# A change to a kernel

A Trainium2 kernel in raw Bass. Each change is traced through the code before it is run; then its result is given, and at the end why.

## The inputs

The reference program's inputs, by name, type and shape:

~~~text
x: float32 [3125, 256]
src: int32 [50000]
dst: int32 [50000]
edge_weight: float32 [50000]
L0_gnn_W: float32 [4, 256, 64]
L0_gnn_a_src: float32 [4, 64, 1]
L0_gnn_a_dst: float32 [4, 64, 1]
L0_mix_W_qkv: float32 [256, 384]
L0_mix_W_out: float32 [128, 256]
L0_mix_b_out: float32 [256]
L0_ffn_attention_mask: float32 [8, 1, 1, 128]
L0_ffn_wr: float32 [256, 1]
L0_ffn_br: float32 [1]
L0_ffn_w1: float32 [256, 1024]
L0_ffn_b1: float32 [1024]
L0_ffn_w2: float32 [1024, 256]
L0_ffn_b2: float32 [256]
~~~

## The kernel

This version passes the check below. Parts that the changes do not touch are left out, as marked.

~~~python
from contextlib import ExitStack
import numpy as np
import concourse.bass as bass
from concourse import mybir
P = 128
F32 = mybir.dt.float32
BF16 = mybir.dt.bfloat16
I32 = mybir.dt.int32
U16 = mybir.dt.uint16
ALU = mybir.AluOpType
ACT = mybir.ActivationFunctionType
AX = mybir.AxisListType
HEADS, OUT_F = 4, 64
MIX_HEADS, DIM_HEAD = 4, 32
NEG_SLOPE, LN_EPS, DEN_EPS = 0.2, 1e-5, 1e-10
LOWEST = -3.0e38
TILES = 4
RING = 4
LISTS = 8
BODY = 5
def gps_layer(nc, x_in, src_in, dst_in, ew_in, gw_in, gas_in, gad_in, wqkv_in, wout_in, bout_in,
              wr_in, br_in, w1_in, b1_in, w2_in, b2_in, out):
    N, D = x_in.shape
    E = src_in.shape[0]
    NB = -(-N // P)
    REST = N - (NB - 1) * P
    HF = HEADS * OUT_F
    ROW = HF + HEADS
    QK = MIX_HEADS * DIM_HEAD
    ADV = HEADS + QK
    HW = ROW + ADV
    FF = w1_in.shape[1]
    FC = FF // P
    KC = D // P
    GE = TILES * P
    NG = -(-E // GE)
    EREST = E - (NG - 1) * GE
    PAD = GE - EREST
    PREST = EREST // TILES
    LOOPS = NG // LISTS
    KSEL = max(1, int(0.5 * N))
    KK = KSEL - 1 if KSEL > 1 else 1
    assert EREST % TILES == 0 and D == HF == 256 and NB % BODY == 0 and QK == P
    htab = nc.dram_tensor("htab", (NB * P, ROW), F32, kind="Internal").ap()
    dstu_d = nc.dram_tensor("dstu_d", (NG, GE), U16, kind="Internal").ap()
    dstm_d = nc.dram_tensor("dstm_d", (NG * GE,), I32, kind="Internal").ap()
    meta_d = nc.dram_tensor("meta_d", (NG, 3), I32, kind="Internal").ap()
    low_d = nc.dram_tensor("low_d", (NG, 1), I32, kind="Internal").ap()
    w_d = nc.dram_tensor("w_d", (NB, P), F32, kind="Internal").ap()
    with ExitStack() as ctx:
        def sb(name, shape, dt=F32):
            return ctx.enter_context(nc.sbuf_tensor(name, shape, dt))
        def sem(name):
            return ctx.enter_context(nc.semaphore(name))
        ps = ctx.enter_context(nc.psum_tensor("ps", [P, 8, 512], F32))
        x = sb("x", [P, NB, D])
        acc = sb("acc", [P, NB, ROW])
        kq = sb("kq", [P, 2, NB * P])
# ... lines 59 to 79 left out
        iota = sb("iota", [P, P])
# ... lines 81 to 103 left out
        G = sb("G", [P, RING, TILES, ROW])
# ... lines 105 to 108 left out
        msg = sb("msg", [P, 2, TILES, ROW])
        oh = sb("oh", [P, 2, TILES, P])
        ohT = sb("ohT", [P, 2, GE], BF16)
        et = sb("et", [P, 2, 17])
# ... lines 113 to 116 left out
        negR = sb("negR", [P, 2])
# ... lines 118 to 126 left out
        ctxT = sb("ctxT", [P, P])
        C2 = sb("C2", [P, D])
        rden = sb("rden", [P, 2, NB, HEADS])
        wtok = sb("wtok", [P, NB])
        wprod = sb("wprod", [P, D])
# ... lines 132 to 138 left out
        rank = sb("rank", [P, NB])
        wrow = kq[:, 0, :]
        junk = kq[:, 1, :]
        wtT = sb("wtT", [NB, P])
        S = {}
        for name in ("constants_ready y_weighted gelu_table masks_ready k_padding_zero wqkv_loaded "
                     "block_iota_ready kmax_of_batch sp_go gp_go dve_go act_go deviation_ready b_out_loaded "
                     "w_loaded late_weights_loaded a_loaded w_times_a w_a_ready stats_ready mean_var_ready "
                     "rstd_ready xn_ready xn_turned xnT_ready h_projected rows_staged attn_dst_v_taken "
                     "kq_projected kq_taken b_out_added dst_loaded table_steps tables_stored ranges_loaded "
                     "last_dst_loaded padding_loaded attn_dst_split kmax_steps k_exp ksum_steps ek_turned "
                     "ek_taken context_summed context_taken c2_multiplied c2_taken mix_multiplied mix_added "
                     "edge_max logit_sum logit_leaky logit_weighted max_turned running_max max_spread "
                     "max_copied exp_ready messages_ready columns_last columns_block attn_dst_last "
                     "attn_dst_block onehot_last onehot_block summed_last summed_block added_last added_block "
                     "added_first sums_split factor_last factor_block factor_first max_kept_first "
                     "max_kept_last max_kept_block final_factors denominator_steps x1_steps weight_ready "
                     "weights_turned weights_taken weights_stored weights_spread counted rank_steps xn2_added "
                     "xn2_ready xn2_turned xn2T_ready hidden_ready gelu_ready y_ready y_taken out_staged "
                     "split_steps acc_zeroed").split():
            S[name] = sem("s_" + name)
        s_x = [sem(f"ld_x{i}") for i in range(NB // BODY)]
        s_tab = [sem(f"s_tab{i}") for i in range(BODY)]
        s_list = [sem(f"s_list{i}") for i in range(LISTS)]
        s_g = [sem(f"gathered{i}") for i in range(RING)]
        s_out = [sem(f"s_out{i}") for i in range(4)]
        FIRST_BATCHES = ((0, 1), (1, BODY - 1))
        TURN_BANKS, MIX_BANKS = (3, 4, 6), (3, 4, 6, 7)
        WT_AT = 6
        DLP = 12
        block = ctx.enter_context(nc.Block())
        def groups(step, peeled=True):
            def run(eng):
                for q in range(LISTS if peeled else 0):
                    step(q, q)
                with eng.Fori(1, LOOPS - 1):
                    for q in range(LISTS):
                        step(None, q)
                for g in range((LOOPS - 1) * LISTS, NG):
                    step(g, g % LISTS)
            return run
        numbers = iter(range(1000))
        def registers(eng, *values):
            made = []
            for v in values:
                made.append(eng.alloc_register(name=f"r{next(numbers)}"))
                eng.reg_mov(made[-1], v)
            return made
        def load_ranges(eng, regs, cursor, slot):
            eng.load([r for k in range(2) for r in regs[slot + k]], meta[0:1, bass.ds(eng.snap(cursor, min_val=0, max_val=NG // 2 - 1) * 6, 6)])
            eng.reg_add(cursor, cursor, 1)
        def blocks_of(eng, regs, slot):
            return tuple(eng.snap(r, min_val=0, max_val=NB - 1) for r in regs[slot])
        @block.sync
        def _(sp):
            with nc.allow_non_contiguous_dma(reason="weights, edge columns"):
                full = (NG - 1) * GE
                def load_tokens(i):
                    lo = i * BODY
                    if i < NB // BODY - 1:
                        sp.dma_start(x[:, lo:lo + BODY, :], x_in[lo * P:(lo + BODY) * P, :].rearrange("(b p) c -> p b c", p=P)).then_inc(s_x[i], 16)
                    else:
                        sp.dma_start(x[:, lo:NB - 1, :], x_in[lo * P:(NB - 1) * P, :].rearrange("(b p) c -> p b c", p=P)).then_inc(s_x[i], 16)
                        sp.wait_ge(S["constants_ready"], 1)
                        sp.dma_start(x[0:REST, NB - 1, :], x_in[(NB - 1) * P:N, :]).then_inc(s_x[i], 16)
                load_tokens(0)
                for kc in range(KC):
                    sp.dma_start(wbig[:, kc, 0:HF].rearrange("k (h o) -> k h o", h=HEADS),
                                 gw_in[:, kc * P:(kc + 1) * P, :].rearrange("h k o -> k h o")).then_inc(S["w_loaded"], 16)
                for which, array in enumerate((gas_in, gad_in)):
                    sp.dma_start(avec[:, which, :], array.rearrange("(a h) o b -> a (h o b)", a=1).to_broadcast([P, HF])).then_inc(S["a_loaded"], 16)
                for kc in range(KC):
                    sp.dma_start(wbig[:, kc, HW - QK:HW], wqkv_in[kc * P:(kc + 1) * P, 2 * QK:3 * QK]).then_inc(S["wqkv_loaded"], 16)
                    sp.dma_start(wqk[:, kc, :], wqkv_in[kc * P:(kc + 1) * P, 0:2 * QK]).then_inc(S["wqkv_loaded"], 16)
                load_tokens(1)
                sp.dma_start(boutb[:, :], bout_in.rearrange("(a d) -> a d", a=1).to_broadcast([P, D])).then_inc(S["b_out_loaded"], 16)
                sp.dma_start(dl[0:NG - 1, :], dst_in[0:full].rearrange("(g j) -> g j", j=GE)).then_inc(S["dst_loaded"], 16)
                sp.dma_start(dl[NG - 1:NG, 0:EREST], dst_in[full:E].rearrange("(g j) -> g j", g=1)).then_inc(S["dst_loaded"], 16)
# ... lines 217 to 227 left out
                sp.dma_start(meta[:, :], meta_d.rearrange("(a g) c -> a (g c)", a=1)).then_inc(S["ranges_loaded"], 16)
                sp.dma_start(low[:, :], low_d.rearrange("(a g) c -> a (g c)", a=1).to_broadcast([P, NG])).then_inc(S["ranges_loaded"], 16)
                sp.wait_ge(S["tables_stored"], 80)
                sp.dma_start(dlast[0:PREST, :], dst_in[full:E].rearrange("(p k) -> p k", k=TILES)).then_inc(S["last_dst_loaded"], 16)
                def store_rows(t):
                    sp.wait_ge(S["rows_staged"], t + 1)
                    sp.dma_start(htab[t * P:(t + 1) * P, :], hst[:, t % BODY, :]).then_inc(s_tab[t % BODY], 16)
                m, row = registers(sp, 4, 0)
                def step(g, q):
                    if g is None or g >= LISTS:
                        sp.wait_ge(S["onehot_last"], m)
                        sp.sem_inc(S["sp_go"], 1)
                        sp.reg_add(m, m, 1)
                    r = sp.snap(row, min_val=0, max_val=NG - 2) if g is None else g
                    last = g == NG - 1
                    sp.dma_start(dstb[:, q, :], dstu_d[bass.ds(r, 1), :].to_broadcast([P, GE])).then_inc(s_list[q], 16)
                    sp.dma_start(dmr[:, q, :], dstm_d[bass.ds(r * GE, GE)].rearrange("(p k) -> p k", k=TILES)).then_inc(s_list[q], 16)
                    for tile, array in ((srcr, src_in), (wtr, ew_in), (dcr, dst_in)):
                        if last:
                            sp.dma_start(tile[0:PREST, q, :], array[full:E].rearrange("(p k) -> p k", k=TILES)).then_inc(s_list[q], 16)
                            sp.dma_start(tile[PREST:P, q, :], array[E - PAD:E].rearrange("(p k) -> p k", k=TILES)).then_inc(S["padding_loaded"], 16)
                        else:
                            sp.dma_start(tile[:, q, :], array[bass.ds(r * GE, GE)].rearrange("(p k) -> p k", k=TILES)).then_inc(s_list[q], 16)
                    sp.reg_add(row, row, 1)
                loads = [(wout[:, :], wout_in),
                         (b2b[:, :], b2_in.rearrange("(a d) -> a d", a=1).to_broadcast([P, D])),
                         (wrb[:, :], wr_in.rearrange("d (a b) -> a (d b)", a=1).to_broadcast([P, D])),
                         (brb[:, :], br_in.rearrange("(a b) -> a b", a=1).to_broadcast([P, 1])),
                         (b1r[:, :], b1_in.rearrange("(c k) -> c k", k=P))]
                loads += [(w1[:, c, :], w1_in[c * P:(c + 1) * P, :]) for c in range(KC)]
# ... lines 258 to 267 left out
                sp.wait_ge(S["weights_stored"], 16)
                sp.dma_start(wrow, w_d.rearrange("(a b) p -> a (b p)", a=1).to_broadcast([P, NB * P])).then_inc(S["weights_spread"], 16)
                for t in range(NB):
                    rows = P if t < NB - 1 else REST
# ... lines 272 to 276 left out
        def _(gp):
            gp.memset(x[:, NB - 1, :], 0.0).then_inc(S["constants_ready"], 1)
            gp.memset(dlast[:, :], -1).then_inc(S["constants_ready"], 1)
            gp.memset(neg1[:, :], -1).then_inc(S["constants_ready"], 1)
            gp.iota(iota[:, :], [[1, P]], base=0, channel_multiplier=0, allow_small_or_imprecise_dtypes=True).then_inc(S["constants_ready"], 1)
            gp.iota(part[:, :], [[0, 1]], base=0, channel_multiplier=1, allow_small_or_imprecise_dtypes=True).then_inc(S["constants_ready"], 1)
            gp.iota(nodeid[:, :], [[P, NB]], base=0, channel_multiplier=1, allow_small_or_imprecise_dtypes=True).then_inc(S["constants_ready"], 1)
            gp.iota(blkbase[:, :], [[P, NB]], base=0, channel_multiplier=0, allow_small_or_imprecise_dtypes=True).then_inc(S["constants_ready"], 1)
            gp.memset(eps[:, :], LN_EPS).then_inc(S["constants_ready"], 1)
            gp.memset(ones[:, :], 1.0).then_inc(S["constants_ready"], 1)
            gp.memset(zrow[:, :], 0.0).then_inc(S["constants_ready"], 1)
            gp.memset(et[:, :, :], LOWEST).then_inc(S["constants_ready"], 1)
            gp.memset(Rlast[:, :], LOWEST).then_inc(S["constants_ready"], 1)
            gp.memset(fsc[:, :], 0.0).then_inc(S["constants_ready"], 1)
            gp.memset(ctxT[:, :], 0.0).then_inc(S["constants_ready"], 1)
            gp.memset(acc[:, :, :], 0.0).then_inc(S["acc_zeroed"], 1)
            for name, c in dict(attn_dst_last=1, logit_sum=1, logit_leaky=1, logit_weighted=1, edge_max=1, max_turned=2, running_max=2,
                                exp_ready=3, max_spread=3, max_copied=3, messages_ready=3, onehot_last=3, summed_last=4, factor_last=4,
                                max_kept_last=4, added_last=5, columns_block=1, attn_dst_block=1, onehot_block=1, summed_block=1,
                                added_block=1, factor_block=1, max_kept_block=1, added_first=1, factor_first=1, max_kept_first=1,
                                sums_split=2).items():
                gp.sem_inc(S[name], c)
            gp.wait_ge(S["b_out_loaded"], 16)
            for t in range(NB):
                if t == NB - BODY:
                    gp.wait_ge(S["tables_stored"], 80)
                    gp.tensor_tensor(iotab, iota[:, :].unsqueeze(1).to_broadcast([P, NB, P]), blkbase[:, :].unsqueeze(2).to_broadcast([P, NB, P]), ALU.add).then_inc(S["block_iota_ready"], 1)
                gp.wait_ge(S["xn_ready"], t + 1)
                gp.tensor_tensor(x[:, t, :], x[:, t, :], boutb[:, :], ALU.add).then_inc(S["b_out_added"], 1)
            for j in range(BODY):
                gp.wait_ge(s_tab[j], 16 * (NB // BODY))
            n, lists = registers(gp, 4, 0)
            def step(g, q):
                if q == 0:
                    gp.reg_add(lists, lists, 16 * 5)
                if g == NG - 1:
                    gp.wait_ge(S["padding_loaded"], 48)
                gp.wait_ge(s_list[q], lists)
                gp.sem_inc(S["gp_go"], 1)
                if g is None or g >= RING:
                    gp.wait_ge(S["messages_ready"], n)
                    gp.sem_inc(S["gp_go"], 1)
                    gp.reg_add(n, n, 1)
                for k in range(TILES):
                    gp.indirect_dma_start(G[:, q % RING, k, :], None, htab, bass.IndirectOffsetOnAxis(ap=srcr[:, q, k:k + 1], axis=0)).then_inc(s_g[q % RING], 16)
            groups(step)(gp)
            for t in range(NB):
                gp.wait_ge(S["xn2_ready"], t + 1)
                gp.tensor_tensor(x[:, t, :], x[:, t, :], acc[:, t, 0:D], ALU.add).then_inc(S["xn2_added"], 1)
            for t in range(NB):
                gp.wait_ge(S["y_taken"], t + 1)
# ... lines 328 to 332 left out
                gp.wait_ge(S["y_weighted"], t + 1)
                gp.tensor_tensor(ob[:, t % 4, :], ob[:, t % 4, :], x[:, t, :], ALU.add).then_inc(S["out_staged"], 1)
        @block.tensor
        def _(pe):
# ... lines 337 to 373 left out
            def add_dst(p, b, columns):
                for k in range(TILES):
                    for j in range(3):
                        m = pe.matmul(ps[:, p, 4 * k:4 * k + 4], ohT[:, columns, k:GE:TILES], ad3[:, bass.ds(b, 1), j, :].rearrange("p a h -> p (a h)"),
                                      start=False, stop=False, skip_group_check=True)
                return m
            def expand(q, ready):
                first, _, last = blocks_of(pe, regs, q)
                p = q % 2
                pe.matmul(ps[:, p, 0:16], zrow[:, 0:P], zrow[:, 0:16], start=True, stop=False, skip_group_check=True)
                with pe.If(first < last):
                    with pe.Fori(first, last) as b:
                        pe.reg_add(expanded, expanded, 1)
                        pe.wait_ge(S["columns_block"], expanded)
                        add_dst(p, b, 1).then_inc(S["attn_dst_block"], 1)
                pe.wait_ge(S["columns_last"], ready)
                add_dst(p, last, 0).then_inc(S["attn_dst_last"], 1)
            def turn(q, ready):
                pe.wait_ge(S["edge_max"], ready)
                pe.transpose(ps[0:1, 2, 0:P], rm[:, q % 2:q % 2 + 1], ident[:, :]).then_inc(S["max_turned"], 1)
            def spread(q, ready):
                pe.wait_ge(S["running_max"], ready)
                if ready is n:
                    pe.wait_ge(S["exp_ready"], n)
                pe.matmul(ps[:, 5, 0:1], ones[:, :], rg[:, q % 2:q % 2 + 1], start=True, stop=True).then_inc(S["max_spread"], 1)
            def add_messages(p, tiles=range(TILES)):
                for k in tiles:
                    m = pe.matmul(ps[:, 3 + p, 0:ROW], oh[:, p, k, :], msg[:, p, k, :], start=(k == 0), stop=(k == TILES - 1))
                return m
            def sums(q, between):
                _, start, last = blocks_of(pe, regs, q)
                p = q % 2
                pe.wait_ge(S["messages_ready"], n)
                pe.wait_ge(S["added_last"], n)
                with pe.If(start < last):
                    with pe.Fori(start, last) as b:
                        pe.wait_ge(S["added_block"], visited)
                        pe.reg_add(visited, visited, 1)
                        pe.wait_ge(S["onehot_block"], visited)
                        add_messages(p).then_inc(S["summed_block"], 1)
                pe.wait_ge(S["added_block"], visited)
                pe.wait_ge(S["onehot_last"], n)
                add_messages(p, [0])
                between()
                add_messages(p, range(1, TILES)).then_inc(S["summed_last"], 1)
            load_ranges(pe, regs, cursor, 0)
            load_ranges(pe, regs, cursor, 2)
            expand(0, 1)
            for t in range(NB + 2):
# ... lines 423 to 426 left out
                if t < NB:
# ... lines 428 to 430 left out
                    if t >= 3:
                        pe.wait_ge(S["ek_taken"], t - 2)
                    pe.transpose(ps[:, TURN_BANKS[t % 3], 0:P], kq[:, 0, t * P:(t + 1) * P], ident[:, :]).then_inc(S["ek_turned"], 1)
                if t >= 2:
                    u = t - 2
                    pe.wait_ge(S["ek_taken"], u + 1)
                    pe.matmul(ps[:, 7, 0:P], adv[:, u, HEADS:ADV], ekt[:, u % BODY, :], start=(u == 0), stop=(u == NB - 1)).then_inc(S["context_summed"], 1)
            spread(0, 3)
            turn(1, 3)
            expand(2, 3)
            pe.wait_ge(S["context_taken"], MIX_HEADS)
            pe.wait_ge(S["late_weights_loaded"], 16 * 9)
            pe.matmul(ps[:, 6, 0:D], ctxT[:, :], wout[:, :], start=True, stop=True).then_inc(S["c2_multiplied"], 1)
            pe.wait_ge(S["c2_taken"], 1)
            for t in range(NB):
                if t >= 4:
                    pe.wait_ge(S["mix_added"], t - 3)
                pe.matmul(ps[:, MIX_BANKS[t % 4], 0:D], kq[:, 1, t * P:(t + 1) * P], C2[:, :], start=True, stop=True).then_inc(S["mix_multiplied"], 1)
            pe.wait_ge(S["mix_added"], NB)
            def step(g, q):
                sums(q, lambda: spread(q + 1, n) if g is None or g + 1 < NG else None)
                if q % 2 == 1 and (g is None or g + 3 < NG):
                    load_ranges(pe, regs, cursor, (q + 3) % LISTS)
                if g is None or g + 2 < NG:
                    turn(q + 2, n)
                if g is None or g + 3 < NG:
                    expand((q + 3) % LISTS, n)
                pe.reg_add(n, n, 1)
            groups(step)(pe)
            def turn_tokens(t):
                pe.wait_ge(S["xn2_ready"], t + 1)
                if t >= 2:
                    pe.wait_ge(S["xn2T_ready"], t - 1)
                for kc in range(KC):
                    m = pe.transpose(ps[:, t % 2, kc * P:(kc + 1) * P], acc[:, t, kc * P:(kc + 1) * P], ident[:, :])
                m.then_inc(S["xn2_turned"], 1)
            def up(t):
                pe.wait_ge(S["xn2T_ready"], t + 1)
                for half in range(2):
                    if t >= 1:
                        pe.wait_ge(S["gelu_ready"], 2 * t - 1 + half)
                    for c in range(half * FC // 2, (half + 1) * FC // 2):
                        for kc in range(KC):
                            m = pe.matmul(ps[:, 2 + half, (c % 4) * P:(c % 4 + 1) * P], w1[:, kc, c * P:(c + 1) * P], xnT[:, t % BODY, kc, :],
                                          start=(kc == 0), stop=(kc == KC - 1))
                    m.then_inc(S["hidden_ready"], 1)
            def down(t):
                pe.wait_ge(S["gelu_ready"], 2 * t + 1)
                if t == 2:
                    pe.wait_ge(S["c2_taken"], 2)
                if t >= 3:
                    pe.wait_ge(S["y_taken"], t - 2)
                for c in range(FC):
                    if c == FC // 2:
                        pe.wait_ge(S["gelu_ready"], 2 * t + 2)
                    m = pe.matmul(ps[:, 4 + t % 3, 0:D], hT[:, t % 2, c, :], w2[:, c, :], start=(c == 0), stop=(c == FC - 1))
                m.then_inc(S["y_ready"], 1)
# ... lines 488 to 500 left out
        def _(act):
            act.wait_ge(S["constants_ready"], 15)
            def deviation(base, n, mvs):
                act.wait_ge(S["mean_var_ready"], mvs)
                act.activation(sd[:, base:base + n], mv[:, base:base + n, 1:2].rearrange("p a b -> p (a b)"), ACT.Sqrt, bias=eps[:, 0:1]).then_inc(S["deviation_ready"], 1)
            def evacuate_kq(t):
                act.wait_ge(S["kq_projected"], t + 1)
                act.activation(kq[:, :, t * P:(t + 1) * P], ps[:, 4 + t % 2, 0:2 * P].rearrange("p (c n) -> p c n", c=2), ACT.Copy).then_inc(S["kq_taken"], 1)
            deviation(0, BODY, BODY)
            for t in range(NB):
# ... lines 511 to 521 left out
            def exponentiate(i):
                lo, hi = i * BODY * P, min((i + 1) * BODY * P, N)
                act.activation(kq[:, 0, lo:hi], kq[:, 0, lo:hi], ACT.Exp, bias=kmax[:, 1:2], accum_out=ksums[:, i:i + 1]).then_inc(S["k_exp"], 1)
            act.wait_ge(S["kmax_steps"], 2)
            exponentiate(0)
            exponentiate(1)
            for t in range(NB):
# ... lines 529 to 531 left out
                if t >= BODY:
                    act.wait_ge(S["context_summed"], t - BODY + 1)
                act.activation(ekt[:, t % BODY, :], ps[:, TURN_BANKS[t % 3], 0:P], ACT.Copy).then_inc(S["ek_taken"], 1)
            act.wait_ge(S["ranges_loaded"], 32)
            n, n3, n5, copies, cursor, blocks, joined = registers(act, 4, 3, 5, 5, 0, 1, 1)
            regs = [registers(act, 0, 0, 0) for _ in range(LISTS)]
            def rescale(f, p, b, done, count, fdone):
                act.sem_inc(S["act_go"], 1)
                act.activation(f[:, p:p + 1], Rlast[:, bass.ds(b, 1)], ACT.Exp, bias=negR[:, p:p + 1]).then_inc(S[done], 1)
                act.wait_ge(S[done], count)
                act.sem_inc(S["act_go"], 1)
                act.activation(Rlast[:, bass.ds(b, 1)], Rsb[:, p:p + 1], ACT.Copy).then_inc(S[fdone], 1)
            def split_sums(q):
                first, start, _ = blocks_of(act, regs, q)
                with act.If(first < start):
                    act.wait_ge(S["summed_last"], n)
                    act.sem_inc(S["act_go"], 1)
                    before = act.snap(n, min_val=5, max_val=NG + 4) - 5
                    for half in range(2):
                        act.activation(parts[:, half, :], ps[:, 3 + q % 2, 0:ROW], ACT.Copy, scale=mask[:, half, bass.ds(before, 1)]).then_inc(S["sums_split"], 1)
            def step(g, q):
                p = q % 2
                if q % 2 == 0:
                    load_ranges(act, regs, cursor, q)
                first, start, last = blocks_of(act, regs, q)
                act.wait_ge(S["max_spread"], n)
                act.activation(negR[:, p:p + 1], ps[:, 5, 0:1], ACT.Copy, scale=-1.0).then_inc(S["max_copied"], 1)
                act.activation(Rsb[:, p:p + 1], ps[:, 5, 0:1], ACT.Copy).then_inc(S["max_copied"], 1)
                act.wait_ge(S["summed_last"], n3)
                act.wait_ge(S["max_copied"], copies)
                act.activation(msg[:, p, :, HF:ROW], et[:, p, 0:16].rearrange("p (k h) -> p k h", k=TILES), ACT.Exp, bias=negR[:, p:p + 1]).then_inc(S["exp_ready"], 1)
                act.wait_ge(S["added_last"], n)
                act.wait_ge(S["max_kept_last"], n)
                act.wait_ge(S["max_kept_first"], joined)
                act.sem_inc(S["act_go"], 1)
                if g != 0:
                    split_sums((q - 1) % LISTS)
                with act.If(start < last):
                    with act.Fori(start, last) as b:
                        act.wait_ge(S["added_block"], blocks)
                        act.wait_ge(S["max_kept_block"], blocks)
                        act.reg_add(blocks, blocks, 1)
                        rescale(fsc, p, b, "factor_block", blocks, "max_kept_block")
                with act.If(first < start):
                    act.reg_add(joined, joined, 1)
                    rescale(fscM, p, first, "factor_first", joined, "max_kept_first")
                act.wait_ge(S["added_block"], blocks)
                act.wait_ge(S["max_kept_block"], blocks)
                act.wait_ge(S["max_kept_first"], joined)
                rescale(fsc, p, last, "factor_last", n5, "max_kept_last")
                for r, by in ((n, 1), (n3, 1), (n5, 1), (copies, 2)):
                    act.reg_add(r, r, by)
            act.wait_ge(S["masks_ready"], 2)
            groups(step)(act)
            act.wait_ge(S["added_last"], n)
            split_sums((NG - 1) % LISTS)
            act.wait_ge(S["max_kept_last"], n)
            act.wait_ge(S["max_kept_block"], blocks)
            act.wait_ge(S["max_kept_first"], joined)
            act.activation(Fin[:, :], Rlast[:, :], ACT.Exp, bias=negR[:, (NG - 1) % 2:(NG - 1) % 2 + 1]).then_inc(S["final_factors"], 1)
            act.wait_ge(S["c2_multiplied"], 2)
            act.activation(b1[:, :], ps[:, 6, 0:FC], ACT.Copy).then_inc(S["c2_taken"], 1)
            def take_tokens(t):
                act.wait_ge(S["xn2_turned"], t + 1)
                if t >= BODY:
                    act.wait_ge(S["hidden_ready"], 2 * (t - BODY + 1))
                act.activation(xnT[:, t % BODY, :, :], ps[:, t % 2, 0:D].rearrange("p (c n) -> p c n", c=KC), ACT.Copy).then_inc(S["xn2T_ready"], 1)
            for base, n in FIRST_BATCHES:
                deviation(base, n, NB + base + n)
                if base == 0:
                    take_tokens(0)
            act.activation(negR[:, 0:1], eps[:, 0:1], ACT.Gelu_apprx_tanh).then_inc(S["gelu_table"], 1)
            for t in range(NB):
                if t + 1 < NB:
# ... lines 606 to 608 left out
                for half in range(2):
                    act.wait_ge(S["hidden_ready"], 2 * t + 1 + half)
                    for c in range(half * FC // 2, (half + 1) * FC // 2):
                        m = act.activation(hT[:, t % 2, c, :], ps[:, 2 + half, (c % 4) * P:(c % 4 + 1) * P], ACT.Gelu_apprx_tanh, bias=b1[:, c:c + 1])
                    m.then_inc(S["gelu_ready"], 1)
                if t == BODY - 2:
# ... lines 615 to 619 left out
        def _(dve):
            dve.wait_ge(S["constants_ready"], 14)
            dve.tensor_scalar(ident[:, :], iota[:, :], part[:, 0:1], None, ALU.is_equal).then_inc(S["constants_ready"], 1)
            dve.tensor_scalar(tri[:, :], iota[:, :], part[:, 0:1], None, ALU.is_lt)
            def statistics(base, n, st0):
                for j in range(n):
                    dve.bn_stats(stats[:, j, :], x[:, base + j, :]).then_inc(S["stats_ready"], 1)
                dve.wait_ge(S["stats_ready"], st0 + n)
                for j in range(n):
                    dve.bn_aggr(mv[:, base + j, :], stats[:, j, :]).then_inc(S["mean_var_ready"], 1)
            def invert(base, n, k):
                dve.wait_ge(S["deviation_ready"], k)
                dve.reciprocal(rstd[:, base:base + n], sd[:, base:base + n]).then_inc(S["rstd_ready"], 1)
                dve.wait_ge(S["rstd_ready"], k)
            def normed(t):
                return dve.tensor_scalar(xn[:, t % BODY, :], x[:, t, :], mv[:, t, 0:1], rstd[:, t:t + 1], ALU.subtract, ALU.mult)
            def evacuate_h(t):
                dve.wait_ge(S["h_projected"], t + 1)
                if t >= BODY:
                    dve.wait_ge(s_tab[t % BODY], 16 * (t // BODY))
                dve.tensor_copy(hst[:, t % BODY, :], ps[:, 2 + t % 2, 0:ROW]).then_inc(S["rows_staged"], 1)
                dve.tensor_copy(adv[:, t, :], ps[:, 2 + t % 2, ROW:HW]).then_inc(S["attn_dst_v_taken"], 1)
            dve.wait_ge(s_x[0], 16)
            statistics(0, BODY, 0)
            dve.wait_ge(S["a_loaded"], 32)
            dve.wait_ge(S["w_loaded"], 32)
            for s in range(2):
                dve.tensor_tensor(aprod[:, s, :, :], wbig[:, :, 0:HF], avec[:, s:s + 1, :].to_broadcast([P, KC, HF]), ALU.mult).then_inc(S["w_times_a"], 1)
            dve.wait_ge(S["w_times_a"], 2)
            for s in range(2):
# ... lines 650 to 654 left out
            def one_block_statistics(t):
                if t % BODY == 0:
                    dve.wait_ge(s_x[t // BODY], 16 if t < NB - BODY else 32)
                    dve.wait_ge(S["mean_var_ready"], t)
                dve.bn_stats(stats[:, t % BODY, :], x[:, t, :]).then_inc(S["stats_ready"], 1)
                if t % BODY == BODY - 1:
                    dve.wait_ge(S["stats_ready"], t + 1)
                    for j in range(BODY):
                        dve.bn_aggr(mv[:, t + 1 - BODY + j, :], stats[:, j, :]).then_inc(S["mean_var_ready"], 1)
# ... lines 664 to 666 left out
            for t in range(NB):
# ... lines 668 to 702 left out
                if j == BODY - 1:
                    dve.wait_ge(S["kq_taken"], t + 1)
                    dve.tensor_reduce(kmaxs[:, i:i + 1], kq[:, 0, i * BODY * P:min((t + 1) * P, N)], AX.X, ALU.max).then_inc(S["kmax_of_batch"], 1)
            dve.wait_ge(S["kmax_of_batch"], NB // BODY)
            dve.tensor_reduce(kmax[:, 0:1], kmaxs[:, :], AX.X, ALU.max).then_inc(S["kmax_steps"], 1)
            dve.wait_ge(S["kmax_steps"], 1)
            dve.tensor_scalar(kmax[:, 1:2], kmax[:, 0:1], -1.0, None, ALU.mult).then_inc(S["kmax_steps"], 1)
            dve.memset(kq[:, 0, N:NB * P], 0.0).then_inc(S["k_padding_zero"], 1)
            dve.wait_ge(S["attn_dst_v_taken"], NB)
            dve.tensor_copy(ad3[:, :, 0, :], adv[:, :, 0:HEADS]).then_inc(S["split_steps"], 1)
            dve.wait_ge(S["split_steps"], 1)
            dve.tensor_tensor(adr[:, :, 0, :], adv[:, :, 0:HEADS], ad3[:, :, 0, :], ALU.subtract).then_inc(S["split_steps"], 1)
            dve.wait_ge(S["split_steps"], 2)
            dve.tensor_copy(ad3[:, :, 1, :], adr[:, :, 0, :]).then_inc(S["split_steps"], 1)
            dve.wait_ge(S["split_steps"], 3)
            dve.tensor_tensor(adr[:, :, 1, :], adr[:, :, 0, :], ad3[:, :, 1, :], ALU.subtract).then_inc(S["split_steps"], 1)
            dve.wait_ge(S["split_steps"], 4)
            dve.tensor_copy(ad3[:, :, 2, :], adr[:, :, 1, :]).then_inc(S["attn_dst_split"], 1)
            dve.wait_ge(S["ranges_loaded"], 32)
            dve.wait_ge(S["acc_zeroed"], 1)
            dve.tensor_scalar(mask[:, 0, :], low[:, :], part[:, 0:1], None, ALU.is_le).then_inc(S["masks_ready"], 1)
            dve.tensor_scalar(mask[:, 1, :], low[:, :], part[:, 0:1], None, ALU.is_gt).then_inc(S["masks_ready"], 1)
# ... lines 725 to 727 left out
                def of_last():
                    dve.tensor_scalar(ohT[:, 0, :], dstb[:, q, :], nodeid[:, bass.ds(last, 1)], None, ALU.is_equal).then_inc(S["columns_last"], 1)
# ... lines 730 to 746 left out
            def look_up(q):
                if q % 2 == 0:
                    load_ranges(dve, regs, cursor, q)
                if q == 0:
                    dve.reg_add(lists, lists, 16 * 5)
            def logits(q, ready, g=None):
                p = q % 2
                e = et[:, p, 0:16]
                e16 = e.rearrange("p (k h) -> p k h", k=TILES)
                def add():
                    if q % RING == 0:
                        dve.reg_add(rows, rows, 16 * TILES)
                    dve.wait_ge(s_g[q % RING], rows)
                    if g == NG - 1:
                        dve.wait_ge(S["padding_loaded"], 48)
                    dve.wait_ge(S["attn_dst_last"], ready)
                    dve.tensor_tensor(e16, ps[:, p, 0:16].rearrange("p (k h) -> p k h", k=TILES), G[:, q % RING, :, HF:ROW], ALU.add).then_inc(S["logit_sum"], 1)
                def leak():
                    dve.wait_ge(S["logit_sum"], ready)
                    dve.scalar_tensor_tensor(out=e, in0=e, scalar=NEG_SLOPE, in1=e, op0=ALU.mult, op1=ALU.max).then_inc(S["logit_leaky"], 1)
                def weight():
                    dve.wait_ge(S["logit_leaky"], ready)
                    dve.tensor_tensor(e16, e16, wtr[:, q, :].unsqueeze(2).to_broadcast([P, TILES, HEADS]), ALU.mult).then_inc(S["logit_weighted"], 1)
                def reduce():
                    dve.wait_ge(S["logit_weighted"], ready)
                    dve.tensor_reduce(rm[:, p:p + 1], e, AX.X, ALU.max).then_inc(S["edge_max"], 1)
                return add, leak, weight, reduce
            def group_max(q, ready):
                dve.wait_ge(S["max_turned"], ready)
                before = LOWEST if ready == 3 else rg[:, (q + 1) % 2:(q + 1) % 2 + 1]
                dve.tensor_scalar(rj[:, :], ps[0:1, 2, 0:P], before, LOWEST, ALU.max, ALU.max, accum_out=rg[:, q % 2:q % 2 + 1]).then_inc(S["running_max"], 1)
            def messages(q):
                p = q % 2
                dve.wait_ge(S["exp_ready"], n)
                ex = msg[:, p, :, HF:ROW].unsqueeze(3).to_broadcast([P, TILES, HEADS, OUT_F])
                dve.tensor_tensor(msg[:, p, :, 0:HF].rearrange("p k (h o) -> p k h o", h=HEADS),
                                  G[:, q % RING, :, 0:HF].rearrange("p k (h o) -> p k h o", h=HEADS), ex, ALU.mult).then_inc(S["messages_ready"], 1)
            def add_block(b, factor, sums, done):
                a = acc[:, bass.ds(b, 1), :].rearrange("p a c -> p (a c)")
                dve.scalar_tensor_tensor(out=a, in0=a, scalar=factor, in1=sums, op0=ALU.mult, op1=ALU.add).then_inc(S[done], 1)
            def one_hot(g, q, b, done):
                d = dlast[:, :] if g == NG - 1 else dcr[:, q, :]
                dve.tensor_tensor(oh[:, q % 2, :, :], iotab[:, bass.ds(b, 1), :].to_broadcast([P, TILES, P]), d.unsqueeze(2).to_broadcast([P, TILES, P]), ALU.is_equal).then_inc(S[done], 1)
            def add_last(q, between=lambda: None):
                first, start, last = blocks_of(dve, regs, q)
                p = q % 2
                total = ps[:, 3 + p, 0:ROW]
                dve.wait_ge(S["summed_last"], n)
                dve.wait_ge(S["factor_last"], n)
                dve.wait_ge(S["added_last"], n)
                dve.wait_ge(S["added_block"], visited)
                dve.sem_inc(S["dve_go"], 1)
                with dve.If(first < start):
                    dve.reg_add(joined, joined, 1)
                    dve.reg_add(parts_made, parts_made, 2)
                    dve.wait_ge(S["factor_first"], joined)
                    dve.wait_ge(S["sums_split"], parts_made)
                    dve.sem_inc(S["dve_go"], 1)
                    add_block(first, fscM[:, p:p + 1], parts[:, 0, :], "added_first")
                    between()
                    dve.wait_ge(S["added_first"], joined)
                    dve.sem_inc(S["dve_go"], 1)
                    add_block(last, fsc[:, p:p + 1], parts[:, 1, :], "added_last")
                with dve.Else():
                    add_block(last, fsc[:, p:p + 1], total, "added_last")
                    between()
            def visit(g, q, between):
                _, start, last = blocks_of(dve, regs, q)
                with dve.If(start < last):
# ... lines 816 to 821 left out
                    with dve.Fori(start, last) as b:
                        one_hot(g, q, b, "onehot_block")
                        dve.wait_ge(S["added_block"], visited)
                        dve.reg_add(visited, visited, 1)
                        dve.wait_ge(S["summed_block"], visited)
                        dve.wait_ge(S["factor_block"], visited)
                        dve.sem_inc(S["dve_go"], 1)
                        add_block(b, fsc[:, q % 2:q % 2 + 1], ps[:, 3 + q % 2, 0:ROW], "added_block")
                    one_hot(g, q, last, "onehot_last")
                    if g is None or g + 1 < NG:
                        group_max(q + 1, n)
                    between()
                with dve.Else():
                    dve.tensor_tensor(oh[:, q % 2, :, :], iota[:, :].unsqueeze(1).to_broadcast([P, TILES, P]),
                                      dmr[:, q, :].unsqueeze(2).to_broadcast([P, TILES, P]), ALU.is_equal).then_inc(S["onehot_last"], 1)
                    if g is None or g + 1 < NG:
                        group_max(q + 1, n)
                    if g != 0:
                        add_last((q - 1) % LISTS, between)
                    else:
                        between()
            look_up(0)
            look_up(2)
            columns(0, 1)
            columns(1, 2)
            for operation in logits(0, 2):
                operation()
            group_max(0, 3)
            for operation in logits(1, 3):
                operation()
            columns(2, 3)
            dve.wait_ge(S["k_exp"], NB // BODY)
            dve.tensor_reduce(ksum[:, 0:1], ksums[:, :], AX.X, ALU.add).then_inc(S["ksum_steps"], 1)
            dve.wait_ge(S["ksum_steps"], 1)
            dve.reciprocal(ksum[:, 1:2], ksum[:, 0:1]).then_inc(S["ksum_steps"], 1)
            dve.wait_ge(S["context_summed"], NB)
            for h in range(MIX_HEADS):
                s = slice(h * DIM_HEAD, (h + 1) * DIM_HEAD)
                dve.tensor_copy(ctxT[s, s], ps[s, 7, s]).then_inc(S["context_taken"], 1)
            dve.wait_ge(S["c2_multiplied"], 1)
            dve.wait_ge(S["ksum_steps"], 2)
            dve.tensor_scalar(C2[:, :], ps[:, 6, 0:D], ksum[:, 1:2], float(DIM_HEAD) ** -0.5, ALU.mult, ALU.mult).then_inc(S["c2_taken"], 1)
            dve.wait_ge(S["b_out_added"], NB)
            for t in range(NB):
                dve.wait_ge(S["mix_multiplied"], t + 1)
                dve.tensor_tensor(x[:, t, :], ps[:, MIX_BANKS[t % 4], 0:D], x[:, t, :], ALU.add).then_inc(S["mix_added"], 1)
            def step(g, q):
                add, leak, weight, reduce = [lambda: None] * 4
                if g is None or g + 2 < NG:
                    add, leak, weight, reduce = logits((q + 2) % LISTS, n, g if g is None else g + 2)
                messages(q)
                if g is None or g + 3 < NG:
                    look_up((q + 3) % LISTS)
                visit(g, q, add)
                leak()
                if g is None or g + 3 < NG:
                    columns((q + 3) % LISTS, n, weight, reduce)
                else:
                    weight()
                    reduce()
                dve.reg_add(n, n, 1)
            dve.wait_ge(S["block_iota_ready"], 1)
            dve.wait_ge(S["last_dst_loaded"], 16)
            groups(step)(dve)
            add_last((NG - 1) % LISTS)
            dve.reg_add(n, n, 1)
            dve.wait_ge(S["added_last"], n)
            dve.wait_ge(S["added_block"], visited)
            dve.wait_ge(S["final_factors"], 1)
            fb = Fin[:, :].unsqueeze(2).to_broadcast([P, NB, HEADS])
            dve.tensor_tensor(rden[:, 0, :, :], acc[:, 0:NB, HF:ROW], fb, ALU.mult).then_inc(S["denominator_steps"], 1)
            dve.wait_ge(S["denominator_steps"], 1)
            dve.tensor_scalar(rden[:, 1, :, :], rden[:, 0, :, :], DEN_EPS, None, ALU.add).then_inc(S["denominator_steps"], 1)
            dve.wait_ge(S["denominator_steps"], 2)
            dve.reciprocal(rden[:, 0, :, :], rden[:, 1, :, :]).then_inc(S["denominator_steps"], 1)
# ... lines 897 to 899 left out
            def add_graph(base, n):
                for j in range(n):
                    t = base + j
                    r = rden[:, 1, t, :].unsqueeze(2).to_broadcast([P, HEADS, OUT_F])
                    dve.tensor_tensor(gsc[:, j, :].rearrange("p (h o) -> p h o", h=HEADS), acc[:, t, 0:HF].rearrange("p (h o) -> p h o", h=HEADS), r, ALU.mult).then_inc(S["x1_steps"], 1)
                dve.wait_ge(S["x1_steps"], 2 * base + n)
                for j in range(n):
                    t = base + j
                    dve.tensor_tensor(x[:, t, :], x[:, t, :], gsc[:, j, :], ALU.add).then_inc(S["x1_steps"], 1)
                dve.wait_ge(S["x1_steps"], 2 * (base + n))
                statistics(base, n, NB + base)
            def norm_tokens(t):
                dve.tensor_scalar(acc[:, t, 0:D], x[:, t, :], mv[:, t, 0:1], rstd[:, t:t + 1], ALU.subtract, ALU.mult).then_inc(S["xn2_ready"], 1)
            def weigh_tokens(t):
                dve.wait_ge(S["xn2_ready"], t + 1)
                if t:
                    dve.wait_ge(S["weight_ready"], t)
                dve.tensor_tensor_reduce(wprod[:, :], acc[:, t, 0:D], wrb[:, :], 1.0, brb[:, 0:1], ALU.mult, ALU.add, wtok[:, t:t + 1]).then_inc(S["weight_ready"], 1)
            def take_output(t):
                dve.wait_ge(S["y_ready"], t + 1)
                dve.wait_ge(S["xn2_added"], t + 1)
                dve.wait_ge(S["weight_ready"], t + 1)
                dve.tensor_tensor(acc[:, t, 0:D], ps[:, 4 + t % 3, 0:D], b2b[:, :], ALU.add).then_inc(S["y_taken"], 1)
            for k, (base, n) in enumerate(FIRST_BATCHES):
                add_graph(base, n)
# ... lines 925 to 938 left out
            def rank_tokens(t):
                wt = wtok[:, t:t + 1]
                lo, hi = t * P, min((t + 1) * P, N)
                if t:
                    dve.wait_ge(S["counted"], 3 * t)
                    dve.tensor_scalar(junk[:, 0:lo], wrow[:, 0:lo], wt, 0.0, ALU.is_ge, ALU.add, accum_out=cnt[:, t, 0:1]).then_inc(S["counted"], 1)
                else:
                    dve.memset(cnt[:, t, 0:1], 0.0).then_inc(S["counted"], 1)
                dve.tensor_scalar(junk[:, lo:N], wrow[:, lo:N], wt, 0.0, ALU.is_gt, ALU.add, accum_out=cnt[:, t, 1:2]).then_inc(S["counted"], 1)
                dve.scalar_tensor_tensor(out=wprod[:, 0:hi - lo], in0=wrow[:, lo:hi], scalar=wt, in1=tri[:, 0:hi - lo], op0=ALU.is_equal, op1=ALU.mult, accum_out=cnt[:, t, 2:3]).then_inc(S["counted"], 1)
                dve.wait_ge(S["counted"], 3 * t + 3)
                dve.tensor_reduce(rank[:, t:t + 1], cnt[:, t, :], AX.X, ALU.add).then_inc(S["rank_steps"], 1)
                dve.wait_ge(S["rank_steps"], 2 * t + 1)
                dve.scalar_tensor_tensor(out=mw[:, t:t + 1], in0=rank[:, t:t + 1], scalar=float(KK), in1=wt, op0=ALU.is_lt, op1=ALU.mult).then_inc(S["rank_steps"], 1)
# ... lines 953 to 962 left out
_INS = ["x", "src", "dst", "edge_weight", "L0_gnn_W", "L0_gnn_a_src", "L0_gnn_a_dst", "L0_mix_W_qkv", "L0_mix_W_out",
        "L0_mix_b_out", "L0_ffn_wr", "L0_ffn_br", "L0_ffn_w1", "L0_ffn_b1", "L0_ffn_w2", "L0_ffn_b2"]
def kernel(**inputs):
# ... lines 966 to 969 left out
    for name in _INS:
        a = np.ascontiguousarray(inputs[name])
        arrays[f"in_{name}"] = a
        args.append(nc.dram_tensor(f"in_{name}", a.shape, mybir.dt.from_np(a.dtype), kind="ExternalInput").ap())
    out = nc.dram_tensor("out_0", inputs["x"].shape, F32, kind="ExternalOutput").ap()
# ... lines 975 to 978 left out
~~~

## The check

Each version is built for the chip and then run in the instruction-level simulator with its race detector on. The run must end, and the outputs must be finite and agree with the reference within bounds. A version can fail by a data race, a semaphore race, a deadlock, NaN or inf, wrong values, a read of memory that it has not written, or a refusal by the build. The simulator fills memory that was never written with NaN and refuses most reads of bytes that still belong to an earlier tile. The race detector takes semaphore waits and drains, with what follows from them, as order. Queue order serves between TensorE's matmuls and transposes, except in the row-tile case below; on another engine it does not order a compute instruction's write after an earlier compute instruction's read, whatever the distance. It also counts as data races, when nothing orders them, two engines on one PSUM bank and 32-partition quadrant, reads included; two matmuls from different row tiles of one tiling mode into one bank and quadrant; and two Pool instructions in which different Q7 cores both read or both write the same 16 partitions, the cores being counted from each operand's start partition. A wait on an engine's compute instruction covers its earlier compute instructions. Most reads of SBUF or PSUM bytes last written under another tensor's name are refused, padding included.

## Change 1, to the kernel above

~~~diff
--- before.py
+++ after.py
@@ -155,15 +155,17 @@
                      "max_kept_last max_kept_block final_factors denominator_steps x1_steps weight_ready "
                      "weights_turned weights_taken weights_stored weights_spread counted rank_steps xn2_added "
                      "xn2_ready xn2_turned xn2T_ready hidden_ready gelu_ready y_ready y_taken out_staged "
-                     "split_steps acc_zeroed").split():
+                     "split_steps acc_zeroed exp_columns iota_taken").split():
             S[name] = sem("s_" + name)
         s_x = [sem(f"ld_x{i}") for i in range(NB // BODY)]
         s_tab = [sem(f"s_tab{i}") for i in range(BODY)]
         s_list = [sem(f"s_list{i}") for i in range(LISTS)]
         s_g = [sem(f"gathered{i}") for i in range(RING)]
         s_out = [sem(f"s_out{i}") for i in range(4)]
+        exq = ps[:, 7, 256:256 + 8 * TILES].rearrange("p (s k h) -> p s k h", s=2, k=TILES)
+        iotap = ps[:, 7, 384:512]
         FIRST_BATCHES = ((0, 1), (1, BODY - 1))
-        TURN_BANKS, MIX_BANKS = (3, 4, 6), (3, 4, 6, 7)
+        TURN_BANKS, MIX_BANKS = (3, 4, 6), (3, 4, 6)
         WT_AT = 6
         DLP = 12
         block = ctx.enter_context(nc.Block())
@@ -291,7 +293,7 @@
             gp.memset(ctxT[:, :], 0.0).then_inc(S["constants_ready"], 1)
             gp.memset(acc[:, :, :], 0.0).then_inc(S["acc_zeroed"], 1)
             for name, c in dict(attn_dst_last=1, logit_sum=1, logit_leaky=1, logit_weighted=1, edge_max=1, max_turned=2, running_max=2,
-                                exp_ready=3, max_spread=3, max_copied=3, messages_ready=3, onehot_last=3, summed_last=4, factor_last=4,
+                                exp_ready=3, exp_columns=3, max_spread=3, max_copied=3, messages_ready=3, onehot_last=3, summed_last=4, factor_last=4,
                                 max_kept_last=4, added_last=5, columns_block=1, attn_dst_block=1, onehot_block=1, summed_block=1,
                                 added_block=1, factor_block=1, max_kept_block=1, added_first=1, factor_first=1, max_kept_first=1,
                                 sums_split=2).items():
@@ -404,6 +406,7 @@
                 _, start, last = blocks_of(pe, regs, q)
                 p = q % 2
                 pe.wait_ge(S["messages_ready"], n)
+                pe.wait_ge(S["exp_columns"], n)
                 pe.wait_ge(S["added_last"], n)
                 with pe.If(start < last):
                     with pe.Fori(start, last) as b:
@@ -443,9 +446,9 @@
             pe.matmul(ps[:, 6, 0:D], ctxT[:, :], wout[:, :], start=True, stop=True).then_inc(S["c2_multiplied"], 1)
             pe.wait_ge(S["c2_taken"], 1)
             for t in range(NB):
-                if t >= 4:
-                    pe.wait_ge(S["mix_added"], t - 3)
-                pe.matmul(ps[:, MIX_BANKS[t % 4], 0:D], kq[:, 1, t * P:(t + 1) * P], C2[:, :], start=True, stop=True).then_inc(S["mix_multiplied"], 1)
+                if t >= 3:
+                    pe.wait_ge(S["mix_added"], t - 2)
+                pe.matmul(ps[:, MIX_BANKS[t % 3], 0:D], kq[:, 1, t * P:(t + 1) * P], C2[:, :], start=True, stop=True).then_inc(S["mix_multiplied"], 1)
             pe.wait_ge(S["mix_added"], NB)
             def step(g, q):
                 sums(q, lambda: spread(q + 1, n) if g is None or g + 1 < NG else None)
@@ -559,7 +562,9 @@
                 act.activation(Rsb[:, p:p + 1], ps[:, 5, 0:1], ACT.Copy).then_inc(S["max_copied"], 1)
                 act.wait_ge(S["summed_last"], n3)
                 act.wait_ge(S["max_copied"], copies)
-                act.activation(msg[:, p, :, HF:ROW], et[:, p, 0:16].rearrange("p (k h) -> p k h", k=TILES), ACT.Exp, bias=negR[:, p:p + 1]).then_inc(S["exp_ready"], 1)
+                e = et[:, p, 0:16].rearrange("p (k h) -> p k h", k=TILES)
+                act.activation(exq[:, p, :, :], e, ACT.Exp, bias=negR[:, p:p + 1]).then_inc(S["exp_ready"], 1)
+                act.activation(msg[:, p, :, HF:ROW], e, ACT.Exp, bias=negR[:, p:p + 1]).then_inc(S["exp_columns"], 1)
                 act.wait_ge(S["added_last"], n)
                 act.wait_ge(S["max_kept_last"], n)
                 act.wait_ge(S["max_kept_first"], joined)
@@ -582,6 +587,7 @@
                 for r, by in ((n, 1), (n3, 1), (n5, 1), (copies, 2)):
                     act.reg_add(r, r, by)
             act.wait_ge(S["masks_ready"], 2)
+            act.wait_ge(S["iota_taken"], 1)
             groups(step)(act)
             act.wait_ge(S["added_last"], n)
             split_sums((NG - 1) % LISTS)
@@ -778,7 +784,7 @@
             def messages(q):
                 p = q % 2
                 dve.wait_ge(S["exp_ready"], n)
-                ex = msg[:, p, :, HF:ROW].unsqueeze(3).to_broadcast([P, TILES, HEADS, OUT_F])
+                ex = exq[:, p, :, :].unsqueeze(3).to_broadcast([P, TILES, HEADS, OUT_F])
                 dve.tensor_tensor(msg[:, p, :, 0:HF].rearrange("p k (h o) -> p k h o", h=HEADS),
                                   G[:, q % RING, :, 0:HF].rearrange("p k (h o) -> p k h o", h=HEADS), ex, ALU.mult).then_inc(S["messages_ready"], 1)
             def add_block(b, factor, sums, done):
@@ -832,7 +838,7 @@
                         group_max(q + 1, n)
                     between()
                 with dve.Else():
-                    dve.tensor_tensor(oh[:, q % 2, :, :], iota[:, :].unsqueeze(1).to_broadcast([P, TILES, P]),
+                    dve.tensor_tensor(oh[:, q % 2, :, :], iotap.unsqueeze(1).to_broadcast([P, TILES, P]),
                                       dmr[:, q, :].unsqueeze(2).to_broadcast([P, TILES, P]), ALU.is_equal).then_inc(S["onehot_last"], 1)
                     if g is None or g + 1 < NG:
                         group_max(q + 1, n)
@@ -858,13 +864,14 @@
             for h in range(MIX_HEADS):
                 s = slice(h * DIM_HEAD, (h + 1) * DIM_HEAD)
                 dve.tensor_copy(ctxT[s, s], ps[s, 7, s]).then_inc(S["context_taken"], 1)
+            dve.tensor_copy(iotap, iota[:, :]).then_inc(S["iota_taken"], 1)
             dve.wait_ge(S["c2_multiplied"], 1)
             dve.wait_ge(S["ksum_steps"], 2)
             dve.tensor_scalar(C2[:, :], ps[:, 6, 0:D], ksum[:, 1:2], float(DIM_HEAD) ** -0.5, ALU.mult, ALU.mult).then_inc(S["c2_taken"], 1)
             dve.wait_ge(S["b_out_added"], NB)
             for t in range(NB):
                 dve.wait_ge(S["mix_multiplied"], t + 1)
-                dve.tensor_tensor(x[:, t, :], ps[:, MIX_BANKS[t % 4], 0:D], x[:, t, :], ALU.add).then_inc(S["mix_added"], 1)
+                dve.tensor_tensor(x[:, t, :], ps[:, MIX_BANKS[t % 3], 0:D], x[:, t, :], ALU.add).then_inc(S["mix_added"], 1)
             def step(g, q):
                 add, leak, weight, reduce = [lambda: None] * 4
                 if g is None or g + 2 < NG:
@@ -881,6 +888,7 @@
                     reduce()
                 dve.reg_add(n, n, 1)
             dve.wait_ge(S["block_iota_ready"], 1)
+            dve.wait_ge(S["iota_taken"], 1)
             dve.wait_ge(S["last_dst_loaded"], 16)
             groups(step)(dve)
             add_last((NG - 1) % LISTS)
~~~

### Trace

1. Hunks in order.
- Two semaphores are added, `exp_columns` and `iota_taken`. `exq` is bank 7 columns 256:288 as (2, 4, 4), and `iotap` is bank 7 columns 384:512. `MIX_BANKS` shrinks to (3, 4, 6).
- `exp_columns` gets a preset of 3 on gpsimd.
- PE `sums` gains a wait on `exp_columns` at `n`.
- The PE mix loop goes to modulo 3, waiting `mix_added` at t - 2.
- ACT writes the exponent twice: to `exq` with `exp_ready`, then to `msg` columns HF:ROW with `exp_columns`. Both read `et` and `negR`.
- ACT waits `iota_taken` before its groups.
- DVE `messages` reads `exq` in place of `msg`.
- The single-block one-hot reads `iotap` in place of `iota`.
- DVE copies `iota` to `iotap`, takes mix banks modulo 3, and waits `iota_taken` before its groups.

2. Layout and operand rules. Bank 7 holds 512 fp32 words; 256 + 32 = 288 and 384 + 128 = 512, so the slices are disjoint and stay in the bank. `messages` has `G` in SBUF and `exq` in PSUM; the one-hot has `iotap` in PSUM and `dmr` in SBUF. The Trainium skill allows VectorE one tensor input from PSUM, which both keep. ACT and DVE write fp32 there, a 4-byte dtype. No operand is illegal.

3. First use of `iotap`. PE writes bank 7 in the context matmuls, and DVE waits `context_summed` at NB before the `ctxT` copies and the new copy. Does a later mix matmul hit bank 7? With (3, 4, 6) it does not. DVE waits `iota_taken` at 1 before reading, and ACT waits the same before its first `exq` write. The bytes are written under `ps` before every read.

4. Mix loop. At t = 3 PE reuses bank 3 and waits `mix_added` >= 1, the reader of t = 0. At t = 4 it waits 2, and at t = NB - 1 it waits NB - 3, the reader of NB - 4. At t = 2 bank 6 was last read by the `C2` instruction, covered by `c2_taken`. The rotation is consistent.

5. Does ACT's `exq` write meet a DVE read of `iotap` in bank 7? ACT's step g+1 waits `max_spread`, raised by `spread(q + 1, n)`, which PE issues inside `sums` after `pe.wait_ge(S["onehot_last"], n)` and after `messages_ready` at `n`. So group g's reads of `exq` and `iotap` are finished before group g+1's exponent. DVE's next access to bank 7 is `messages` of g+1, which waits `exp_ready` at n + 1. With g = 0: ACT needs `max_spread` 5, which follows `onehot_last` 4. The bank alternates under waits. The other DVE reads in between are of banks 0/1, 2 and 3/4.

6. Counts for `exp_columns`. Preset 3, so group 0 makes 4 and PE's `n` of 4 matches the neighbouring `messages_ready` wait. gpsimd adds this preset before `max_spread`'s, and ACT's first step waits `max_spread` 4, which needs that later preset, so ACT's increment comes after it. The semaphore arithmetic holds, and no cycle appears: the second activation waits on nothing new.

7. Readers of `exp_ready` before the change: DVE's `messages` and PE's `spread`. For `spread`, the wait protects bank 5, which ACT read for `negR` and `Rsb`; ACT waits `max_copied` before the first exponent, so `exp_ready` still covers it. For DVE, the old `exp_ready` also proved that ACT's only read of `et[:, p, 0:16]` was over. Now the second activation, after the one that raises `exp_ready`, reads the same `et` slot. Who overwrites it?

8. DVE in step g calls `logits((q + 2) % LISTS, ...)`; (q + 2) % 2 = p, so `add` writes the same 16 columns of `et`: `dve.tensor_tensor(e16, ps[:, p, 0:16]..., G..., ALU.add)`. Then `leak` and `weight` rewrite them. DVE never waits `exp_columns` itself, so an order must come through another wait.

9. Trace g = 0, `n` = 4, in the single-block case. DVE waits `exp_ready` >= 4, issues `messages(0)`, then the Else one-hot, then `group_max(1, 4)`, which waits `max_turned` 4: preset 2 plus `turn(0)` and `turn(1)`, both before the PE group loop. Then `between()` is `add` for group 2. It waits `s_g[2]`, whose group 2 gathers were issued with no compute wait (2 < RING), and `attn_dst_last` 4: preset 1 plus expands 0, 1, 2, also before the loop. None follows ACT's second exponent of group 0. ACT may still read `et[:, 0, 0:16]` while DVE writes it.

10. Middle trip, g = 10, `n` = 14, single block. `max_turned` 14 and `attn_dst_last` 14 come from PE step 9, whose `sums` waited only `exp_columns` 13. The gather for group 12 waited `messages_ready` of group 8. `add_last` of group 9 waits `summed_last` 14 (PE step 9), `factor_last` 14 (ACT step 9's rescale), `added_last` 14 and `added_block`. ACT step 9 precedes ACT step 10's exponents, so these do not cover the second one.

11. Can a branch close it? In `add_last` with first < start, DVE waits `sums_split`, which `split_sums` raises in ACT step g after both exponents, so `between()` is covered there. In `visit` with start < last, DVE waits `summed_block`, and PE had waited `exp_columns` at `n`; that also covers it. Left open is a single-block group whose predecessor also has first = start: `add_block(last, ..., total, "added_last")` followed by `between()` with no such wait. Some of `visit` is left out, but those lines sit inside the If branch, not the Else.

12. Is that branch met? It is the ordinary case when a run of 512 edges stays within one block, and the separate `dmr` one-hot exists for it. The range values themselves come from `meta`, whose making is left out, so their frequency is inferred. The time of `messages` and the one-hot makes a real overlap unlikely, but between these two instructions the check counts only waits and drains, with what follows from them.

13. Other reads by the second activation. `negR[:, p]` is next rewritten by ACT in step g+2, after `max_spread` from PE step g+1, which follows the `exp_columns` wait of step g. The `msg` columns it writes are read by PE after `exp_columns`, and reuse waits `summed_last` at `n3`. Both close.

14. Weighing. Bank 7, counts, mix rotation and operand rules hold. The fault is the write of `et` by `add` against the second exponent's read: `exp_ready` is raised one read too early. It arises on every unsplit single-block trip regardless of timing, possibly as early as group 0. The forecast is a data race in SBUF on `et`.

Verdict before the run: it fails with a data race (chance of passing: 6 in 100).

### Result

The version failed with a data race.

~~~text
RaceCondition: Single-core race (core 0)
WRITE(et) without proper synchronization with prior op READ(et) which is Activation instruction #89, but this WRITE is only synchronized with Activation instructions through #88.
Prior Instruction I-6155 : ACT Activation out=[dt.float32@msg_set+256:[[2080, 128], [260, 4], [1, 4]]] in=[dt.float32@et_set:[[34, 128], [1, 16]], dt.float32@negR_set:[[2, 128], [1, 1]], 1, 0] func=ActivationFunctionType.Exp  update:S[s_exp_columns]++1
Current Instruction I-9772 : DVE TensorTensor wait:S[s_attn_dst_last]>=R[DVE_r63] out=[dt.float32@et_set:[[34, 128], [1, 16]]] in=[dt.float32@ps_set:[[4096, 128], [1, 16]], dt.float32@G_set+2336:[[4160, 128], [260, 4], [1, 4]]] op=AluOpType.add  update:S[s_logit_sum]++1
~~~

## Trying a fix

Steps 7 to 9 found this fault. Activation #89 (I-6155) is the second exponent, raising `exp_columns`; #88 is the first. I-9772 is `add` rewriting `et` slot 0, synchronized only through #88. A wait in `add` covers both branches of `visit`.

~~~diff
--- before.py
+++ after.py
@@ -764,4 +764,5 @@
                         dve.reg_add(rows, rows, 16 * TILES)
                     dve.wait_ge(s_g[q % RING], rows)
+                    dve.wait_ge(S["exp_columns"], ready)
                     if g == NG - 1:
                         dve.wait_ge(S["padding_loaded"], 48)
~~~

In step g, `ready` is `n` = g + 4, exactly the count after group g's second exponent, so `add` for group g + 2 follows that read; `leak` and `weight` follow `add`. The early calls wait for 2 and 3, which the preset meets. That exponent waits on nothing from the same DVE step, so no cycle appears. Bank 7's later use in left-out lines remains the chief risk, and it looks small. Chance of passing: 90 in 100.

The patched version passed the check.

The run confirms that the wait closes the race on `et` and that no second fault shows in the check; the patched version was not run on a chip. The patch cures the fault. On trips that `sums_split` or `summed_block` already covered, its wait repeats an order. It gives up the overlap of `add` with the second exponent. A wait before `visit` would do too, but would also hold back the one-hot.

## Why change 1 failed

The check takes waits, with what follows from them, as order, and a wait on a compute instruction's count covers that instruction, earlier compute instructions on its engine and what that engine had waited for by then, but not the later ones on its engine. In the working kernel one exponent read `et` and raised `exp_ready`, so the wait in `messages` protected the slot.

On a chip the engines run in parallel and unsynchronised access is a hazard, as the Trainium skill says; whether the late read would meet the write is not run.

The trace in hindsight. Steps 7 to 9 decided it.

Step 14 is too wide where it says the fault arises "on every unsplit single-block trip". By step 11 a trip whose predecessor has first < start is covered through `sums_split`, and the last two groups have no `add`. A group with first < start = last also takes the Else branch, so what leaves the trip open is the predecessor, or its absence at group 0, not the group's own split, as the "also" of step 11 has it.

DVE's start of `n`, `turn(0)` and `expand(1)` stand in left-out lines, so step 9 and the fix infer them from the presets and the neighbouring waits. The Else branch that step 11 leaves open is printed in full, but step 12 guessed how often it is met; the message settles that an open trip was met, which may be group 0: `G_set+2336` is ring slot 2 and the `et` slot is 0. The patched version settles the bank 7 doubts for the checker.

To carry over. When a change adds a later read of a buffer, check on every branch that the buffer's next writer is ordered after that read, by a wait on the count which the read raises or by another wait or an explicit drain from which that order follows. A count raised by an earlier read alone does not give it.
